# A change to a kernel

A Trainium2 kernel in raw Bass. Each change is traced through the code before it is run; then its result is given, and at the end why.

## The inputs

The reference program's inputs, by name, type and shape:

~~~text
x: float32 [4, 256, 128]
cond_1024: float32 [4, 128]
L0_cond_W_mod: float32 [128, 768]
L0_cond_b_mod: float32 [768]
L0_cond_W_qkv: float32 [128, 3072]
L0_cond_W_out: float32 [1024, 128]
L0_cond_b_out: float32 [128]
L0_cond_W1: float32 [128, 512]
L0_cond_b1: float32 [512]
L0_cond_W2: float32 [512, 128]
L0_cond_b2: float32 [128]
L1_cond_w_norm1: float32 [128]
L1_cond_t1_w1: float32 [128, 128]
L1_cond_t1_b1: float32 [128]
L1_cond_t1_w2: float32 [128, 256]
L1_cond_t1_b2: float32 [256]
L1_cond_w_norm2: float32 [128]
L1_cond_t2_w1: float32 [128, 128]
L1_cond_t2_b1: float32 [128]
L1_cond_t2_w2: float32 [128, 256]
L1_cond_t2_b2: float32 [256]
L1_cond_wq: float32 [128, 128]
L1_cond_bq: float32 [128]
L1_cond_wk: float32 [128, 128]
L1_cond_bk: float32 [128]
L1_cond_wv: float32 [128, 128]
L1_cond_bv: float32 [128]
L1_cond_wo: float32 [128, 128]
L1_cond_bo: float32 [128]
L1_cond_w_gate: float32 [128, 512]
L1_cond_w_up: float32 [128, 512]
L1_cond_w_down: float32 [512, 128]
L2_cond_wi: float32 [128, 128]
L2_cond_ni: float32 [128]
L2_cond_wf: float32 [128, 128]
L2_cond_nf: float32 [128]
L2_cond_wg: float32 [128, 128]
L2_cond_ng: float32 [128]
L2_cond_wo: float32 [128, 128]
L2_cond_no_: float32 [128]
L2_cond_gn: float32 [128]
L2_cond_wm1: float32 [1024, 128]
L2_cond_nm1: float32 [128]
L2_cond_wm2: float32 [128, 512]
L2_cond_nm2: float32 [512]
L2_cond_wa0: float32 [128, 128]
L2_cond_na0: float32 [128]
L2_cond_wa1: float32 [1152, 128]
L2_cond_na1: float32 [128]
L2_cond_wa2: float32 [128, 576]
L2_cond_na2: float32 [576]
L2_cond_wa3: float32 [768, 128]
L2_cond_ba3: float32 [768]
L2_cond_na3: float32 [128]
L2_cond_wr: float32 [768]
L2_cond_wa4: float32 [768, 768]
L2_cond_ba4: float32 [768]
L2_cond_na4: float32 [768]
L3_cond_norm_g: float32 [128]
L3_cond_norm_b: float32 [128]
L3_cond_Wq: float32 [128, 128]
L3_cond_bq: float32 [128]
L3_cond_Wk: float32 [128, 128]
L3_cond_bk: float32 [128]
L3_cond_Wv: float32 [128, 128]
L3_cond_bv: float32 [128]
L3_cond_emb_W: float32 [128, 256]
L3_cond_emb_b: float32 [256]
L3_cond_sn_g: float32 [128]
L3_cond_sn_b: float32 [128]
L3_cond_out_W: float32 [128, 128]
L3_cond_out_b: float32 [128]
~~~

## The kernel

This version passes the check below. Parts that the changes do not touch are left out, as marked.

~~~python
import concourse.bass as bass
import numpy as np
from concourse import mybir
from contextlib import ExitStack
F32 = mybir.dt.float32
BF16 = mybir.dt.bfloat16
F32R = mybir.dt.float32r
ALU = mybir.AluOpType
ACT = mybir.ActivationFunctionType
AX = mybir.AxisListType.X
P = 128
NB, SEQ = 4, 256
QT = SEQ // P
TT_ = NB * QT
TOK = NB * SEQ
H = 16
DH0, DH1 = 64, 8
INNER = H * DH0
# ... lines 19 to 23 left out
def columns(sizes):
    at, n = {}, 0
    for name, size in sizes:
        at[name] = (n, n + size)
        n += size
    return at, n
# ... lines 30 to 42 left out
QUANT = [("wa0", P * P), ("wa1", 2 * ADA * P), ("wa2", ADA * P), ("wa3", OUT6 * P), ("wa4", OUT6 * OUT6),
         ("wi", P * P), ("wf", P * P), ("wg", P * P), ("wo", P * P), ("wm1", 2 * FF * P), ("wm2", FF * P)]
QI = {name: n for n, (name, _) in enumerate(QUANT)}
SUMS = [("wa0", 0, P), ("wa1", 0, 768), ("wa1", 768, 2 * ADA), ("wa2", 0, 6 * P), ("wa3", 0, OUT6)]
# ... lines 47 to 53 stand in the diff
        sems = {}
        def S(name):
            if name not in sems:
                sems[name] = ctx.enter_context(nc.semaphore(name))
            return sems[name]
# ... lines 59 to 67 left out
        ident = tabs[:, slice(*TAB["ident"])]
# ... lines 69 to 71 left out
        def part(t, at, name, a=0, b=None):
            s, e = at[name]
# ... lines 74 to 78 left out
        xT = sb("xT", [P, TOK])
        big = sb("big", [P, 4 * TOK])
# ... lines 81 to 90 left out
        def views(area, *named):
            found, n = [], 0
            for shape in named:
                size = int(np.prod(shape))
# ... lines 95 to 103 left out
        nmax = sb("nmax", [P, NB * H // 8, QT, 8])
        rrec = sb("rrec", [P, 2, H])
# ... lines 106 to 110 left out
        qmx = xn[:, 0, :]
        km = sb("km", [P, NB])
        ks = sb("ks", [P, NB])
# ... lines 114 to 125 stand in the diff
        VW = 168
        qk, turned, vz, oT, a4row, a4use = views(area[:, LAYER1_END:], (2, 2 * P), (2 * P,), (TT_, VW), (4, SEQ), (OUT6,), (OUT6,))
        qT, kT, vs, pT = views(area[:, :], (2, 8 * SEQ), (2, 8 * SEQ), (2, QT * INNER), (4, QT * SEQ))
        prob, aT = views(big[:, :], (4, QT * SEQ), (8 * SEQ,))
# ... lines 130 to 133 left out
        par, fT, fTm = views(area[:, :], (NB, OUT6), (TOK,), (TT_, P))
        U_AT = NB * OUT6 + TOK + TT_ * P
# ... lines 136 to 139 left out
        junk, qi, qiT, hq, hqT = views(areab[:, 2 * JUNK_AT:], (2, FF), (3, TT_, P), (3, TOK), (QT, FF), (2, 4, P))
        CTX_AT = JUNK_AT + (2 * FF + 2 * 3 * TOK + QT * FF + 2 * 4 * P) // 2
# ... lines 142 to 151 left out
        junk1, = views(areab[:, 2 * (LAYER1_END + 6 * P + TT_ * VW + 4 * SEQ):], (2, FF))
# ... lines 153 to 158 left out
        bank = [ctx.enter_context(nc.psum_tensor(f"bank{i}", [P, 512], F32)) for i in range(8)]
        bankb = [b[:, :].bitcast(BF16) for b in bank]
        block = ctx.enter_context(nc.Block())
        def row_bc(r, n):
            return r.unsqueeze(1).to_broadcast([r.shape[0], n, r.shape[1]])
# ... lines 164 to 193 left out
        NH = NB * H
        LAG = 14
        STEPS = NH + 22
# ... lines 197 to 199 left out
        PAIRS = NB * H // 2
# ... lines 201 to 222 left out
        def octet(i, offset):
            return at_step(i, offset, 8, NH // 8)
        def quad(i, offset):
            return at_step(i, offset, 4, NH // 4)
        def out_tile(i, offset):
            return [2 * b + q for q in range(QT) for b in at_step(i, offset + q, H, NB)]
        QKV_STEP, ROPE_STEP, HIGH_STEP, LOW_STEP, PART_STEP = (1, 3), (2, 4), (7, 8), (8, 9), (9, 10, 11, 12)
        def of_batch(i, steps):
            b, j = i // H + 1, i % H
            return [len(steps) * b + n for n, at in enumerate(steps) if at == j and b < NB]
        def shared_uses():
            uses = [("qkv", t) for t in range(QT)] + [("part", n) for n in range(4)]
            for i in range(STEPS):
                uses += [("max", o) for o in octet(i, MAX_TURN)]
                uses += [("qkv", t) for t in of_batch(i, QKV_STEP)]
                uses += [("part", n) for n in of_batch(i, PART_STEP)]
# ... lines 239 to 243 left out
        SHARED_TAKEN = {"qkv": "a1_qkv", "part": "a1_taken", "max": "a1_mTs", "out": "a1_norm", "att": "a1_aT",
# ... lines 245 to 248 left out
            use = SHARED.index((kind, n))
            return (SHARED_TAKEN[SHARED[use - 2][0]], SHARED[use - 2][1] + 1) if use >= 2 else ("xT", 2 * NB + 2)
        def parts_of(i, low, dt):
# ... lines 252 to 257 stand in the diff
               "wr": a4[0][:, 0:OUT6], "wa4": a4[2][:, 0:OUT6]}
        DST = {"wa0": a4[2], "wa1": a4[2], "wa2": a4[2], "wa3": a4[0], "wa4": params}
        def m1_bank(u):
# ... lines 261 to 267 stand in the diff
            return parts_of(i, 1, F32R)
        def rope_of(i, b):
            return tab_[:, 4 * i + b % 2 * QT:4 * i + b % 2 * QT + QT, :].rearrange("p t (h d) -> p (t h) d", d=DH1)
        @block.sync
# ... lines 272 to 292 left out
        def _(pool):
# ... lines 294 to 297 left out
            pool.tensor_tensor(rstd[:, :], rstd[:, :], halves[:, 0:TT_], ALU.pow).then_inc(S("n0a_rstd"), 1)
            def batch_rstd(b):
                pool.wait_ge(S("a0_variance"), b + 1)
                pool.tensor_tensor(rstd[:, 0:QT], rstd[:, 0:QT], halves[:, 0:QT], ALU.pow).then_inc(S("a0_rstd"), 1)
# ... lines 302 to 307 stand in the diff
                    r = dev2[:, n, 4 * half:4 * half + 4]
                    if tag in STATS:
                        pool.wait_ge(S("stats"), nth(STATS, tag, half))
                        pool.tensor_scalar(r, mv[:, 4 * half:4 * half + 4, 1], eps, None, ALU.add
# ... lines 312 to 320 left out
            def whole_weights(name, lo=0, hi=None):
                j = QI[name]
                r = AC if name == "wa2" else P
                src = wa2s[:, :] if name == "wa2" else part(w2s, W2, name)
                dst = wa2q[:, :] if name == "wa2" else part(w2q, W2, name)
                src, dst = src[:, lo:hi], dst[:, lo:hi]
                pool.tensor_scalar(src, src, wscale[0:r, j:j + 1], MAGIC, ALU.mult, ALU.add).then_inc(S("wq_step"), 1)
                pool.wait_ge(S("wq_step"), steps[0] + 1)
                pool.tensor_scalar(src, src, MAGIC, 1.0, ALU.subtract, ALU.min).then_inc(S("wq_step"), 1)
                pool.wait_ge(S("wq_step"), steps[0] + 2)
                steps[0] += 2
                return pool.tensor_scalar(dst, src, -1.0, None, ALU.max)
# ... lines 333 to 370 left out
        def _(act):
            def acti(o, i, f, **kw):
                return nc.scalar.activation(o, i, f, **kw)
            act.wait_ge(S("col_in"), 16)
            acti(silu_c[:, :], part(cols, COL, "c"), ACT.Silu).then_inc(S("silu_c"), 1)
            def modulated(tag, half, scale, bias, f=ACT.Identity):
                act.wait_ge(S("normed_T"), nth(NORMS, tag, half))
                for b in (2 * half, 2 * half + 1):
                    acti(xT[:, b * SEQ:(b + 1) * SEQ], bank[6 + half][:, (b % 2) * SEQ:(b % 2 + 1) * SEQ],
                         f, scale=scale(b), bias=bias(b)).then_inc(S("xT"), 1)
            def squares(tag, half, src, into):
# ... lines 382 to 384 left out
                for t in half_of(half):
                    m = acti(into[:, half, (t % 4) * P:(t % 4 + 1) * P], src(t), ACT.Square,
# ... lines 387 to 391 left out
            def take_unit(i):
                b, j = i // UNITS, i % UNITS
                act.wait_ge(S("a0_unit"), i + 1)
                src = bank[unit_bank(i)][:, :]
                if j < 4:
                    acti(qT[:, b % 2, 2 * j:2 * j + 2, :], src.rearrange("p (c q) -> p c q", c=2), ACT.Copy,
                         scale=float(DH0) ** -0.5).then_inc(S("a0_qv"), 1)
                elif j >= 8:
                    u = j - 8
                    acti(vs[:, b % 2, u // 2, u % 2 * 512:(u % 2 + 1) * 512], src, ACT.Copy).then_inc(S("a0_qv"), 1)
            def exponents(n):
# ... lines 403 to 405 left out
                for q in range(QT):
                    e = acti(prob[:, n % 4, q, :], bank[n % 4][:, q * SEQ:(q + 1) * SEQ], ACT.Exp,
                             bias=nmax0[:, n % 4, q:q + 1], accum_out=rsum0[:, n % 4, q:q + 1])
                e.then_inc(S("a0_exp"), 1)
            def take_outputs0(p):
                act.wait_ge(S("a0_PV"), p + 1)
                acti(aT[:, p % 8, :], bank[6][:, 0:SEQ], ACT.Copy).then_inc(S("a0_aT"), 1)
            def weight_sum(n):
# ... lines 414 to 421 left out
                acti(absolute[0:r, 0:hi - lo], w, ACT.Abs, accum_out=wsum[0:r, n:n + 1]).then_inc(S("wsum"), 1)
# ... lines 423 to 441 left out
            for i in range(2):
                acti(hid1[:, i, :], bank[3][:, 4 * i:4 * i + 4], ACT.Silu,
# ... lines 444 to 446 left out
            for u in range(8):
                act.wait_ge(S("m0_hmm"), u + 1)
                j, half = u % 4, u // 4
                acti(big[:, j * TOK + half * 512:j * TOK + half * 512 + 512], bank[u][:, :], ACT.Gelu,
# ... lines 451 to 453 left out
            act.wait_ge(S("ada_cols"), 1)
            modulated("n1a", 0, lambda b: ada1[:, 0, b:b + 1], lambda b: ada1[:, 1, b:b + 1])
            act.wait_ge(S("x_ready"), 2)
            squares("n1a", 1, lambda t: xs[:, t, :], junk1)
            modulated("n1a", 1, lambda b: ada1[:, 0, b:b + 1], lambda b: ada1[:, 1, b:b + 1])
            def high_parts(m):
                b, i = m // 2, m % 2
                act.wait_ge(S("a1_rope"), QT * (b + 1))
                if b >= 1:
# ... lines 463 to 470 stand in the diff
                high_parts(m)
            for n in range(4):
                take_part(n)
            act.wait_ge(S("adr_in"), 16)
            acti(SRC["wa0"], SRC["wa0"], ACT.Silu).then_inc(S("silu_row"), 1)
            def ada_square(name):
                n, width = list(ADA_DEVIATIONS).index(name), ADA_DEVIATIONS[name]
                acti(a4[1][:, 0:width], SRC[name], ACT.Square, accum_out=a4s[:, 2:3]).then_inc(S("ada_square"), 1)
            def ada_result(name, s):
# ... lines 480 to 482 left out
                acti(DST[name][:, lo:hi], bank[7][0:NB, 0:hi - lo], ACT.Copy, scale=a4s[:, 5:6]
                     ).then_inc(S("ada_piece"), 1)
            def weave(i):
                if i == WEAVE["wa2"] - 1:
                    act.wait_ge(S("ada_piece"), ada_pieces("wa2"))
                    acti(a4[0][:, 0:ADA], a4[2][:, 0:ADA], ACT.Silu).then_inc(S("silu_row"), 1)
# ... lines 489 to 504 left out
            def exponents1(n):
                act.wait_ge(S("a1_ST"), n + 1)
                if n >= 6:
                    act.wait_ge(S("a1_PV"), (n - 6) // 4 + 1)
                acti(pT1[n % 6], bank[2 + n % 2][:, :], ACT.Exp).then_inc(S("a1_exp"), 1)
            def take_max(o):
                act.wait_ge(S("a1_mT"), o + 1)
                acti(mT[:, o % 2, :], bank[shared_bank("max", o)][:, 0:SEQ], ACT.Copy).then_inc(S("a1_mTs"), 1)
            def take_values(g):
# ... lines 514 to 516 left out
                acti(oT[:, g % 4, :], bank[4][:, 0:SEQ], ACT.Copy).then_inc(S("a1_o"), 1)
            def take_outputs(half):
                act.wait_ge(S("a1_aTmm"), half + 1)
                acti(aT1[half], bank[shared_bank("att", half)][:, :], ACT.Copy).then_inc(S("a1_aT"), 1)
# ... lines 521 to 531 stand in the diff
                    high_parts(m)
                for n in of_batch(i - 1, PART_STEP):
                    take_part(n)
                if i == ATT_TAKE:
                    take_outputs(0)
                weave(i)
            def take_par(pieces):
                for k in pieces:
                    act.wait_ge(S("par_mm"), k + 1)
                    acti(par[:, k // 2, k % 2 * 384:(k % 2 + 1) * 384], bank[2 + k % 3][:, 0:384], ACT.Copy
# ... lines 542 to 548 left out
            for u in range(8):
                act.wait_ge(S("m1_mm"), 2 * u + 1)
                j, half = u % 4, u // 4
                acti(big[:, j * TOK + half * 512:j * TOK + half * 512 + 512], bank[m1_bank(2 * u)][:, :],
# ... lines 553 to 555 left out
            def turned(k):
                name, half = WHOLE[k]
                act.wait_ge(S("whole_T"), k + 1)
                acti(qiT[:, PLACE[name], half * 512:half * 512 + 512], bankb[6 + k % 2][:, 0:512],
                     ACT.Copy).then_inc(S("whole_Ts"), 1)
            def product(n, dst, f):
                name, half = WHOLE[n]
                act.wait_ge(S("h2_mm"), n + 1)
                for t in half_of(half):
                    m = acti(dst[:, t, :], two(n)[:, t % 4, :], f, scale=am2[:, half, PLACE[name], t % 4:t % 4 + 1])
# ... lines 566 to 569 left out
            for k in (1, 3, 5):
                name, half = WHOLE[k]
                act.wait_ge(S("l2_scale"), half + 1)
                for t in range(4):
                    o = u3[:, half, PLACE[name], t, :]
                    m = acti(o, o, ACT.Copy, scale=qs[:, half, PLACE[name], t:t + 1])
                m.then_inc(S("h2_scaled"), 1)
            def forgets_T(half):
                act.wait_ge(S("h2_fT"), half + 1)
                acti(fT[:, half * 512:half * 512 + 512], bank[half][:, :], ACT.Copy).then_inc(S("h2_fTs"), 1)
# ... lines 580 to 605 left out
            def hidden_squares(t):
# ... lines 607 to 609 left out
                m = acti(junk[:, t % 2, :], big[:, t * FF:(t + 1) * FF], ACT.Square,
# ... lines 611 to 615 left out
            def hidden_turned(t):
                act.wait_ge(S("m2_hqT"), t + 1)
                acti(hqT[:, t % 2, :, :], bankb[t % 2][:, 0:512], ACT.Copy).then_inc(S("m2_hqTs"), 1)
            act.wait_ge(S("squared"), 2 * len(SQUARED) - 2)
            for t in range(2 * TT_):
                if t < TT_:
                    act.wait_ge(S("m2_mm"), t + 1)
                    acti(big[:, t * FF:(t + 1) * FF], bank[2 * (t % 2) + 2][:, :], ACT.Silu,
# ... lines 624 to 627 left out
                if 0 <= r < TT_ and r % 2 == 0:
                    act.wait_ge(S("l2_scale"), 7 + r // 4)
                    acti(hidn[:, r, :], hidn[:, r, :], ACT.Copy, scale=qs[:, r // 4, 1, r % 4:r % 4 + 1]
# ... lines 631 to 635 left out
            for half in range(2):
                act.wait_ge(S("l3_kmm"), half + 1)
                acti(fT[:, half * 512:half * 512 + 512], bank[half][:, :], ACT.Identity,
                     bias=part(cols, COL, "bk3")).then_inc(S("l3_k"), 1)
            for b in range(NB):
                act.wait_ge(S("l3_kmax"), b // 2 + 1)
                acti(fT[:, b * SEQ:(b + 1) * SEQ], fT[:, b * SEQ:(b + 1) * SEQ], ACT.Exp, bias=km[:, b:b + 1],
                     accum_out=ks[:, b:b + 1]).then_inc(S("l3_kexp"), 1)
            def exp_queries(half):
                act.wait_ge(S("l3_qsub"), half + 1)
                h4 = slice(4 * half, 4 * half + 4)
                acti(ta[:, h4, :], ta[:, h4, :], ACT.Exp).then_inc(S("l3_qexp"), 1)
            exp_queries(0)
            for half in range(2):
                act.wait_ge(S("l3_kT"), half + 1)
                acti(tb[:, 4 * half:4 * half + 4, :], two(half), ACT.Copy).then_inc(S("l3_kt"), 1)
            exp_queries(1)
            for half in range(2):
                act.wait_ge(S("l3_qT"), half + 1)
                acti(xT[:, half * 512:half * 512 + 512], bank[3 + half][:, :], ACT.Copy).then_inc(S("l3_q"), 1)
                act.wait_ge(S("l3_y"), half + 1)
                acti(ta[:, 4 * half:4 * half + 4, :], two(half), ACT.Copy).then_inc(S("l3_ys"), 1)
# ... lines 658 to 660 left out
        def _(pe):
            mm = nc.tensor.matmul
# ... lines 663 to 665 left out
            for j in range(6):
                m = mm(bank[0][:, 4 * j:4 * j + 4], part(w0s, W0, "mod", j * P, (j + 1) * P), silu_c[:, :],
# ... lines 668 to 670 left out
            for b in range(NB):
                for g in range(2):
                    o = (b % 2) * 2 * P + g * P
                    m = mm(bank[1 + b // 2][:, o:o + P], silu_rep[:, b, :],
# ... lines 675 to 685 left out
            def unit(i):
# ... lines 687 to 695 left out
                to, rhs = bank[unit_bank(i)], xT[:, b * SEQ:(b + 1) * SEQ]
                if j < 8:
                    pe.wait_ge(S("wq0_in" if j < 4 else "wk0_in"), 16)
                    for cc in range(2):
                        at = (j // 4) * INNER + (2 * (j % 4) + cc) * P
                        m = mm(to[:, cc * SEQ:(cc + 1) * SEQ], part(w0s, W0, "qkv", at, at + P), rhs,
                               start=True, stop=True)
                else:
                    pe.wait_ge(S("wv0_in"), 16)
                    u = j - 8
                    m = mm(to[:, :], xT[:, b * SEQ + u // 2 * P:b * SEQ + (u // 2 + 1) * P],
# ... lines 707 to 709 left out
            def pair_scores(p):
# ... lines 711 to 715 left out
                for q in range(QT):
                    for a in range(2):
                        r = slice(a * DH0, (a + 1) * DH0)
                        m = mm(bank[(2 * p + a) % 4][:, q * SEQ:(q + 1) * SEQ], qT[r, b % 2, c, q * P:(q + 1) * P],
# ... lines 720 to 722 left out
            def turn0(n):
# ... lines 724 to 728 left out
                for k in range(QT):
                    for q in range(QT):
                        m = nc.tensor.transpose(bank[4 + n % 2][:, k * SEQ + q * P:k * SEQ + (q + 1) * P],
                                                prob[:, n % 4, q, k * P:(k + 1) * P], ident)
                m.then_inc(S("a0_T"), 1)
            def pair_values(p):
# ... lines 735 to 739 left out
                for k in range(QT):
                    for a in range(2):
                        n = 2 * p + a
                        m = mm(bank[6][a * DH0:(a + 1) * DH0, 0:SEQ], vs[:, b % 2, k, (2 * c + a) * DH0:(2 * c + a + 1) * DH0],
                               pT[:, n % 4, k, :], start=(k == 0), stop=(k == QT - 1))
                m.then_inc(S("a0_PV"), 1)
            def result(b):
# ... lines 747 to 752 left out
                for q in range(QT):
                    for c in range(8):
                        m = mm(bank[7][:, q * P:(q + 1) * P], aT[:, c, q * P:(q + 1) * P],
# ... lines 756 to 778 left out
            for n, (name, lo, hi) in enumerate(SUMS):
                j = QI[name]
                m = mm(bank[5][:, j:j + 1], ones[:, :], wsum[:, n:n + 1], start=(lo == 0),
# ... lines 782 to 784 left out
            for i in range(2):
                m = mm(bank[3][:, 4 * i:4 * i + 4], part(w1s, W1, ("t1w1", "t2w1")[i]), part(cols, COL, "c"),
# ... lines 787 to 789 left out
            for i in range(2):
                for half in range(2):
                    m = mm(bank[4][:, 8 * i + 4 * half:8 * i + 4 * half + 4],
# ... lines 793 to 795 left out
            for half in range(2):
                m = mm(bank[4][:, 16 + 4 * half:20 + 4 * half], part(w3s, W3, "emb", half * P, (half + 1) * P),
# ... lines 798 to 802 left out
            def down_half(tag, w, at, name, half, to, ready):
                pe.wait_ge(S(ready[0]), ready[1])
                for t in half_of(half):
                    for j in range(4):
                        m = mm(two(to)[:, t % 4, :], big[:, j * TOK + t * P:j * TOK + (t + 1) * P],
                               part(w, at, name, j * P, (j + 1) * P), start=(j == 0), stop=(j == 3))
                m.then_inc(S(tag), 1)
            for u in range(8):
# ... lines 811 to 814 left out
                m = mm(bank[u][:, :], part(w0s, W0, "w1", j * P, (j + 1) * P), xT[:, half * 512:half * 512 + 512],
# ... lines 816 to 825 left out
            def qkv1(t):
                pe.wait_ge(S("xT"), 2 * NB + t // QT + 1)
                to = to_shared("qkv", t)
                mm(to[:, 0:3 * P], xT[:, t * P:(t + 1) * P], part(w1s, W1, "qkv"), start=True, stop=True
                   ).then_inc(S("a1_qkvmm"), 1)
            def turn_part(n):
                b, i, c = n // 4, n // 2 % 2, n % 2
                pe.wait_ge(S("a1_lo"), 2 * b + i + 1)
                to = to_shared("part", n)
                for g in range(2):
                    for t in range(QT):
                        m = nc.tensor.transpose(to[:, g * SEQ + t * P:g * SEQ + (t + 1) * P],
# ... lines 838 to 852 stand in the diff
                to = to_shared("max", o)
                for q in range(QT):
# ... lines 855 to 870 stand in the diff
                if g >= 1:
                    pe.wait_ge(S("a1_o"), g)
                for k in range(QT):
                    for n in range(4 * g, 4 * g + 4):
                        at = n % H * (DH1 + 1)
                        m = mm(bank[4][head_rows(n), 0:SEQ], vz[:, n // H * QT + k, at:at + 32],
                               pT1[n % 6][:, k * SEQ:(k + 1) * SEQ], start=(k == 0), stop=(k == QT - 1))
                m.then_inc(S("a1_PV"), 1)
            def turn_values(n):
                b, q = n // QT, n % QT
                pe.wait_ge(S("a1_o"), 4 * b + 4)
                to = to_shared("out", n)
                for g in range(4):
                    m = nc.tensor.transpose(to[:, g * P:(g + 1) * P], oT[:, g, q * P:(q + 1) * P], ident)
                m.then_inc(S("a1_oT"), 1)
            pe.wait_ge(S("msel"), 1)
# ... lines 887 to 900 left out
            def ada_product(name, s):
# ... lines 902 to 907 left out
                for ch in range(n):
                    m = mm(bank[7][0:NB, 0:hi - lo], a4T[0:r, ch, :], ada_weight(name, ch, lo, hi),
# ... lines 910 to 918 left out
            def turn_outputs(half):
                pe.wait_ge(S("a1_norm"), 4 * half + 4)
                to = to_shared("att", half)
                for t in half_of(half):
                    m = nc.tensor.transpose(to[:, (t % 4) * P:(t % 4 + 1) * P], att1[:, t, :], ident)
                m.then_inc(S("a1_aTmm"), 1)
            def outputs(half):
                pe.wait_ge(S("a1_aT"), half + 1)
                to = to_shared("wo", half)
                for t in half_of(half):
                    m = mm(to[:, (t % 4) * P:(t % 4 + 1) * P], aT1[half][:, (t % 4) * P:(t % 4 + 1) * P],
                           part(w1s, W1, "wo"), start=True, stop=True)
                m.then_inc(S("a1_ymm"), 1)
            for i in range(STEPS):
                for o in octet(i, MAX_TURN):
                    turn_max(o)
                if i < NH:
                    scores1(i)
                if 0 <= i - LAG < NH:
                    scores_less_max(i - LAG)
                for t in of_batch(i, QKV_STEP):
                    qkv1(t)
                for n in of_batch(i, PART_STEP):
# ... lines 942 to 951 left out
            def par_products(pieces):
                for k in pieces:
# ... lines 954 to 956 left out
                    mm(bank[2 + k % 3][:, 0:384], part(tabs, TAB, "sel", b * P, (b + 1) * P)[0:NB, :],
# ... lines 958 to 964 left out
            for u in range(16):
# ... lines 966 to 980 left out
                m = mm(bank[m1_bank(u)][:, :], part(w1s, W1, "up" if up else "gate", j * P, (j + 1) * P),
# ... lines 982 to 995 left out
            def whole_product(k, to):
                name, half = WHOLE[k]
                pe.wait_ge(S("whole_Ts"), k + 1)
                for t in half_of(half):
                    m = mm(two(to)[:, t % 4, :], qiT[:, PLACE[name], t * P:(t + 1) * P], part(w2q, W2, name),
# ... lines 1001 to 1003 left out
            def half_T(done, src, half, to):
                for t in half_of(half):
                    m = nc.tensor.transpose(two(to)[:, t % 4, :], src(t), ident)
# ... lines 1007 to 1027 left out
            def hidden_product(t):
# ... lines 1029 to 1032 left out
                for s in range(2):
                    m = mm(bank[2 * (t % 2) + 2 + s][:, :], qiT[:, 0, t * P:(t + 1) * P],
# ... lines 1035 to 1040 left out
            for t in range(TT_ + 1):
# ... lines 1042 to 1049 left out
                if t >= 1:
                    r = t - 1
                    pe.wait_ge(S("m2_hqTs"), r + 1)
                    for c in range(4):
                        m = mm(two(6 + r // 4)[:, r % 4, :], hqT[:, r % 2, c, :], part(w2q, W2, "wm2", c * P, (c + 1) * P),
# ... lines 1055 to 1059 left out
            for half in range(2):
                pe.wait_ge(S("xT"), 4 * NB + 2 * half + 2)
                mm(bank[half][:, :], part(w3s, W3, "qkv", 2 * P, 3 * P), xT[:, half * 512:half * 512 + 512],
                   start=True, stop=True).then_inc(S("l3_kmm"), 1)
            for t in range(TT_):
                mm(bank[2 + t // 2][:, (t % 2) * 2 * P:(t % 2 + 1) * 2 * P], xT[:, t * P:(t + 1) * P],
# ... lines 1066 to 1069 left out
            def contexts(half):
                pe.wait_ge(S("l3_kt"), half + 1)
                pe.wait_ge(S("l3_v"), half + 1)
                for b in (2 * half, 2 * half + 1):
                    for k in range(QT):
                        m = mm(two(2 + 3 * half)[:, b, :], tb[:, b * QT + k, :], big[:, (b * QT + k) * P:(b * QT + k + 1) * P],
# ... lines 1076 to 1098 left out
        def _(dve):
# ... lines 1100 to 1164 left out
            def worths(tag, half, at, n, weight, step):
                wait_dev(tag, half)
                after(step)
                r = dev2[:, dev_index(tag), 4 * half:4 * half + 4].unsqueeze(1).to_broadcast([P, n, 4])
                a, q = am2[:, half, at:at + n, :], qs[:, half, at:at + n, :]
                link(tt(a, top2[:, half, at:at + n, :], r))
# ... lines 1171 to 1173 left out
                V.scalar_tensor_tensor(a, a, 1.0 / 127.0, wclip[:, QI[weight]:QI[weight] + n].unsqueeze(2)
                                       .to_broadcast([P, n, 4]), ALU.mult, ALU.mult).then_inc(S("l2_scale"), 1)
# ... lines 1176 to 1181 left out
            def residual(half, src, at, j, ready, n):
                dve.wait_ge(S(ready), n)
                for t in half_of(half):
                    m = V.scalar_tensor_tensor(ta[:, t, :], src[:, t % 4, :], am2[:, half, at, t % 4:t % 4 + 1],
                                               par_of(t, j), ALU.mult, ALU.mult)
                after(mark(m))
                h4 = slice(4 * half, 4 * half + 4)
# ... lines 1189 to 1191 left out
            V.tensor_copy(silu_rep[:, :, :], silu_c[:, :].unsqueeze(2).to_broadcast([P, NB, P])).then_inc(S("silu_rep"), 1)
# ... lines 1193 to 1208 left out
            link(tt(mod0[:, :, :], bank[0][:, 0:24].rearrange("p (j b) -> p j b", b=NB),
                    part(cols, COL, "b_mod").unsqueeze(2).to_broadcast([P, 6, NB]), ALU.add))
# ... lines 1211 to 1233 left out
            def worth0(p):
                dve.wait_ge(S("a0_exp"), 2 * p + 2)
                at = 2 * p % 4
                V.reciprocal(rrec0[:, at:at + 2, :], rsum0[:, at:at + 2, :]).then_inc(S("a0_rec"), 1)
# ... lines 1238 to 1291 left out
            link(tt(wclip[:, :], bank[5][:, 0:len(QUANT)], part(tabs, TAB, "inv_n")))
# ... lines 1293 to 1295 left out
            link(tt(ada1[:, 0:2, :], bank[4][:, 0:8].rearrange("p (j b) -> p j b", b=NB),
                    part(cols, COL, "t1b2").unsqueeze(2).to_broadcast([P, 2, NB]), ALU.add))
            link(tt(ada1[:, 2:4, :], bank[4][:, 8:16].rearrange("p (j b) -> p j b", b=NB),
                    part(cols, COL, "t2b2").unsqueeze(2).to_broadcast([P, 2, NB]), ALU.add))
            for i, w in ((0, "wn1"), (2, "wn2")):
                link(ts(ada1[:, i, :], ada1[:, i, :], 1.0, part(cols, COL, w), ALU.add, ALU.mult))
            link(tt(emb3[:, :, :], bank[4][:, 16:24].rearrange("p (j b) -> p j b", b=NB),
                    part(cols, COL, "embb").unsqueeze(2).to_broadcast([P, 2, NB]), ALU.add))
# ... lines 1304 to 1307 left out
            def mlp_out(half):
                dve.wait_ge(S("m0_ymm"), half + 1)
                h4 = slice(4 * half, 4 * half + 4)
# ... lines 1311 to 1318 left out
            def table(t, name, lo, hi):
                return part(tabs, TAB, name, t % QT * 2 * DH1, (t % QT + 1) * 2 * DH1)\
                    .rearrange("p (i d) -> p i d", i=2)[:, :, lo:hi].unsqueeze(2).to_broadcast([P, 2, H, hi - lo])
# ... lines 1322 to 1325 left out
            def take_qkv(t):
                dve.wait_ge(S("a1_qkvmm"), t + 1)
                src = bank[shared_bank("qkv", t)]
                tt(vz[:, t, 0:H * (DH1 + 1)].rearrange("p (h c) -> p h c", c=DH1 + 1)[:, :, 0:DH1],
                   src[:, 2 * P:3 * P].rearrange("p (h d) -> p h d", d=DH1),
                   part(rows, ROW, "bqkv1", 2 * P, 3 * P).rearrange("p (h d) -> p h d", d=DH1), ALU.add)
                tt(qk[:, t % 2, :], src[:, 0:2 * P], part(rows, ROW, "bqkv1", 0, 2 * P),
                   ALU.add).then_inc(S("a1_qkv"), 1)
            def rope(t):
                dve.wait_ge(S("a1_qkv"), t + 1)
                if t >= 4:
                    dve.wait_ge(S("a1_lo"), 2 * (t // QT - 1))
                tt(roped(t), heads(qk[:, t % 2, :], 0, 8), table(t, "cos", 0, 8))
                if t >= 1:
                    dve.wait_ge(S("a1_rope"), t)
                tt(heads(turned, 0, 4), heads(qk[:, t % 2, :], 4, 8), table(t, "sin", 0, 4))
                link(tt(heads(turned, 4, 8), heads(qk[:, t % 2, :], 0, 4), table(t, "sin", 4, 8)))
                tt(roped(t), roped(t), heads(turned, 0, 8), ALU.add).then_inc(S("a1_rope"), 1)
            def low_parts(m):
                b, i = m // 2, m % 2
                dve.wait_ge(S("a1_hi"), m + 1)
                tt(lo_of(i), rope_of(i, b).unsqueeze(2).to_broadcast([P, QT * H, 2, DH1]), hi_of(i, F32), ALU.subtract
                   ).then_inc(S("a1_lo"), 1)
            def top1(n):
                dve.wait_ge(S("a1_S"), n + 1)
                V.tensor_reduce(nmax[:, n // 8, :, n % 8], bank[n % 2][:, :].rearrange("p (q k) -> p q k", q=QT), AX,
                                ALU.max, negate=True).then_inc(S("a1_max"), 1)
            def max_parts(o):
# ... lines 1354 to 1357 left out
                src = nmax[:, o, :, :].unsqueeze(2).to_broadcast([P, QT, 8, 8])
                link(V.tensor_copy(both[:, :, :, :, 0], src))
                tt(both[:, :, :, :, 1], src, both[:, :, :, :, 0].bitcast(F32), ALU.subtract).then_inc(S("a1_nm"), 1)
            def normalise1(n):
# ... lines 1362 to 1366 left out
                tt(att1[:, n, :].rearrange("p (h d) -> p h d", d=DH1), o[:, :, 0:DH1],
                   rrec[:, n % 2, :].unsqueeze(2).to_broadcast([P, H, DH1])).then_inc(S("a1_norm"), 1)
            dve.wait_ge(S("vz_ones"), 1)
            V.tensor_copy(msel[:, :], part(tabs, TAB, "msel")).then_inc(S("msel"), 1)
# ... lines 1371 to 1428 left out
            def attention_out(half):
                dve.wait_ge(S("a1_ymm"), half + 1)
                h4 = slice(4 * half, 4 * half + 4)
# ... lines 1432 to 1435 left out
            for i in range(STEPS):
                for o in octet(i, MAX_PARTS):
                    max_parts(o)
                if i < NH:
                    top1(i)
                for t in of_batch(i - 1, QKV_STEP):
                    take_qkv(t)
                for t in of_batch(i - 1, ROPE_STEP):
                    rope(t)
                for m in of_batch(i, LOW_STEP):
# ... lines 1446 to 1456 left out
            def gated_hidden(u):
# ... lines 1458 to 1460 left out
                o = big[:, j * TOK + half * 512:j * TOK + half * 512 + 512]
                tt(o, o, bank[m1_bank(2 * u + 1)][:, :]).then_inc(S("m1_u"), 1)
            def mlp_out1(half):
                dve.wait_ge(S("m1_ymm"), half + 1)
                h4 = slice(4 * half, 4 * half + 4)
# ... lines 1466 to 1493 left out
            def gated(half):
                dve.wait_ge(S("h2_act"), 5 + half)
                h4 = slice(4 * half, 4 * half + 4)
                return mark(tt(fTm[:, h4, :], fTm[:, h4, :], row_bc(part(rows, ROW, "gn"), 4)))
            for half in range(2):
                dve.wait_ge(S("h2_act"), 3 + half)
                h4 = slice(4 * half, 4 * half + 4)
# ... lines 1501 to 1504 left out
                for b in (2 * half, 2 * half + 1):
                    V.tensor_tensor_scan(xT[:, b * SEQ:(b + 1) * SEQ], fT[:, b * SEQ:(b + 1) * SEQ],
                                         bank[2 + half][:, (b % 2) * SEQ:(b % 2 + 1) * SEQ], 0.0,
# ... lines 1508 to 1580 left out
            for half in range(2):
                h4, b2 = slice(4 * half, 4 * half + 4), slice(2 * half, 2 * half + 2)
                m = tt(batched(xs[:, h4, :]), batched(xs[:, h4, :]),
                       fTm[:, b2, :].unsqueeze(2).to_broadcast([P, 2, QT, P]), ALU.add)
# ... lines 1585 to 1591 left out
            def heads_of(half):
                return slice(half * 4 * H, (half + 1) * 4 * H)
            def by_head(v):
                return v.unsqueeze(2).to_broadcast([P, 4 * H, DH1])
            for half in range(2):
                hs = heads_of(half)
                for t in half_of(half):
                    dve.wait_ge(S("l3_qv"), t // 2 * 2 + 2)
                    src = bank[2 + t // 2][:, (t % 2) * 2 * P:(t % 2 + 1) * 2 * P]
                    tt(big[:, t * P:(t + 1) * P], src[:, P:2 * P], part(rows, ROW, "bqv3", P, 2 * P), ALU.add)
                    m = tt(ta[:, t, :], src[:, 0:P], part(rows, ROW, "bqv3", 0, P), ALU.add)
# ... lines 1603 to 1624 left out
            for half in range(2):
                dve.wait_ge(S("l3_omm"), half + 1)
                h4 = slice(4 * half, 4 * half + 4)
                link(tt(batched(ta[:, h4, :]), batched(two(half)),
                        cond[:, 2 * half:2 * half + 2, :].unsqueeze(2).to_broadcast([P, 2, QT, P])))
                tt(ta[:, h4, :], ta[:, h4, :], xs[:, h4, :], ALU.add).then_inc(S("result"), 1)
def shape_tables():
    at, n = columns(TABLES)
    t = np.zeros((P, n), np.float32)
    pos = np.arange(SEQ, dtype=np.float32)
    inv = (1.0 / (np.float32(10000.0) ** (np.arange(0, DH1, 2, dtype=np.float32) / np.float32(DH1)))).astype(np.float32)
    ang = (pos[:, None] * inv[None, :]).astype(np.float32)
    ang = np.concatenate([ang, ang], axis=1)
    cos, sin = np.cos(ang), np.sin(ang)
    sin[:, :DH1 // 2] *= -1.0
    scale = np.float32(DH1) ** np.float32(-0.5)
    for name, v in (("cos", cos), ("sin", sin)):
        both = np.stack([v * scale, v], axis=1)
        both = both.reshape(QT, P, 2 * DH1).transpose(1, 0, 2).reshape(P, -1)
        t[:, slice(*at[name])] = both
# ... lines 1645 to 1655 stand in the diff
    return t
def chunks(w):
    return w.reshape(-1, P, w.shape[1]).transpose(1, 0, 2).reshape(P, -1)
def kernel(**inputs):
    import concourse.bacc as _bacc
    from concourse.bass_utils import run_bass_kernel_spmd as _run
    a = {k: np.asarray(v) for k, v in inputs.items()}
# ... lines 1663 to 1665 left out
    w0 = np.concatenate([L(0, "W_mod"), L(0, "W_qkv"), chunks(L(0, "W_out")), L(0, "W1"), chunks(L(0, "W2"))], 1)
    w1 = np.concatenate([L(1, "t1_w1"), L(1, "t1_w2"), L(1, "t2_w1"), L(1, "t2_w2"), L(1, "wq"), L(1, "wk"),
                         L(1, "wv"), L(1, "wo"), L(1, "w_gate"), L(1, "w_up"), chunks(L(1, "w_down"))], 1)
    w2 = np.concatenate([L(2, "wa0").T, L(2, "wa1").T, L(2, "wa3").T, chunks(L(2, "wa4").T), L(2, "wi").T,
                         L(2, "wf").T, L(2, "wg").T, L(2, "wo").T, L(2, "wm1").T, chunks(L(2, "wm2").T)], 1)
    wa2 = L(2, "wa2").T.reshape(6, AC, P).transpose(1, 0, 2).reshape(AC, -1)
    w3 = np.concatenate([L(3, "Wq"), L(3, "Wv"), L(3, "Wk"), L(3, "out_W"), L(3, "emb_W")], 1)
    def col(v):
        return v.reshape(-1, P).T
    cols = np.concatenate([c.T, col(L(0, "b_mod")), col(L(0, "b1")), col(L(1, "t1_b1")), col(L(1, "t1_b2")),
# ... lines 1676 to 1679 left out
    rows = np.concatenate([bm[2 * P:3 * P], bm[5 * P:], L(0, "b_out"), L(0, "b2"), L(1, "bq"), L(1, "bk"),
                           L(1, "bv"), L(1, "bo"), L(2, "ni"), L(2, "nf"), L(2, "ng"), L(2, "no_"), L(2, "gn"),
                           L(2, "nm1"), L(2, "nm2"), L(3, "bq"), L(3, "bv"), L(3, "out_b"), c.reshape(-1)])
    shared = np.concatenate([L(2, n) for n in ("na0", "na1", "na2", "na3", "ba3", "wr", "na4", "ba4")])
    adr = np.concatenate([c, np.broadcast_to(shared, (NB, shared.size))], 1)
    arrays = {"x": a["x"].reshape(TOK, P), "w0": w0, "w1": w1, "w2": w2, "wa2": wa2, "w3": w3, "col": cols,
              "row": rows[None, :], "adr": adr, "tab": shape_tables()}
    arrays = {k: np.ascontiguousarray(v) for k, v in arrays.items()}
    nc = _bacc.Bacc("TRN2", target_bir_lowering=False, num_devices=1)
    args = [nc.dram_tensor(n, v.shape, F32, kind="ExternalInput").ap() for n, v in arrays.items()]
    out = nc.dram_tensor("out", (TOK, P), F32, kind="ExternalOutput").ap()
    cond_seq_kernel(nc, *args, out)
    r = _run(nc, [arrays], core_ids=[0])
    return r.results[0]["out"].reshape(NB, SEQ, P)
~~~

## The check

Each version is built for the chip and then run in the instruction-level simulator with its race detector on. The run must end, and the outputs must be finite and agree with the reference within bounds. A version can fail by a data race, a semaphore race, a deadlock, NaN or inf, wrong values, a read of memory that it has not written, or a refusal by the build. The simulator fills memory that was never written with NaN and refuses most reads of bytes that still belong to an earlier tile.

## Change 1, to the kernel above

~~~diff
--- before.py
+++ after.py
@@ -47,7 +47,7 @@
 SUMS += [("wa4", i * OUT6, (i + 1) * OUT6) for i in range(6)]
 SUMS += [("wi", 0, P), ("wf", 0, P), ("wg", 0, P), ("wo", 0, P), ("wm1", 0, 2 * FF), ("wm2", 0, FF)]
 TABLES = [("cos", QT * 2 * DH1), ("sin", QT * 2 * DH1), ("ident", P), ("blocks", P),
-          ("sel", NB * P), ("inv_n", 11), ("msel", 2 * P)]
+          ("sel", NB * P), ("inv_n", 11), ("msel", 8)]
 def cond_seq_kernel(nc, x, w0, w1, w2, wa2, w3, col, row, adr, tab, out):
     ctx = ExitStack()
     with ctx:
@@ -114,12 +114,13 @@
         def placed(name, shape, dt=F32):
             return ctx_area.enter_context(nc.sbuf_tensor(name, shape, dt))
         with ExitStack() as ctx_area:
-            qaT = placed("qaT", [P, 4, TOK], F32R)
-            kaT = placed("kaT", [P, 4, TOK], F32R)
+            qaT = placed("qaT", [P, 4, 2 * SEQ], F32R)
+            kaT = placed("kaT", [P, 4, 2 * SEQ], F32R)
+            kaM = placed("kaM", [P, H, SEQ], F32R)
             mT = placed("mT", [P, 2, SEQ], F32R)
             nmx = placed("nmx", [P, QT, P], F32R)
-            msel = placed("msel", [P, 2 * P], F32R)
-        LAYER1_END = 8 * TOK + 2 * SEQ + QT * P + 2 * P
+            msel = placed("msel", [P, 8], F32R)
+        LAYER1_END = 16 * SEQ + H * SEQ + 2 * SEQ + QT * P + 8
         AREA = H * SEQ + 8 * SEQ + QT * INNER + 3 * QT * SEQ + 2 * QT * SEQ + QT * INNER + 8 * SEQ
         area = sb("area", [P, AREA])
         areab = area[:, :].bitcast(BF16)
@@ -252,6 +253,9 @@
             t = qka[:, i].rearrange("p t (h r d) -> p (t h) r d", r=4, d=DH1)
             t = t[:, :, low::2, :] if i == 0 else t[:, :, 2 * low:2 * low + 2, :]
             return t.bitcast(dt) if dt is not F32 else t
+        def masked_key(n):
+            r = head_rows(n)
+            return kaM[r, n % H, :], kaT[r, n % H // 4, n // H % 2 * SEQ:(n // H % 2 + 1) * SEQ]
         def head_rows(n):
             return slice(32 * (n % 4), 32 * (n % 4) + 32)
         SRC = {"wa0": part(adrs, ADR, "c"), "wa1": a4[2][:, 0:P], "wa2": a4[0][:, 0:ADA], "wa3": a4[2][:, 0:P],
@@ -261,7 +265,7 @@
             return u if u < 8 else (u - 6) % 8
         def part_place(n):
             b, i, c = n // 4, n // 2 % 2, n % 2
-            return (qaT, kaT)[i][:, 2 * c:2 * c + 2, b * SEQ:(b + 1) * SEQ]
+            return (qaT, kaT)[i][:, 2 * c:2 * c + 2, b % 2 * SEQ:(b % 2 + 1) * SEQ]
         def hi_of(i, dt=F32R):
             return parts_of(i, 0, dt)
         def lo_of(i):
@@ -302,6 +306,7 @@
             for b in range(NB):
                 batch_rstd(b)
             pool.memset(vz[:, :, :], 1.0).then_inc(S("vz_ones"), 1)
+            pool.memset(kaM[:, :, :].bitcast(F32), 0.0).then_inc(S("kaM_zero"), 1)
             def deviation(tag, which=(0, 1)):
                 n, (eps, width) = dev_index(tag), DEVIATIONS[tag]
                 for half in which:
@@ -463,8 +468,18 @@
                     act.wait_ge(S("a1_part"), 4 * (b - 1) + 2 * (i + 1))
                 acti(hi_of(i), rope_of(i, b).unsqueeze(2).to_broadcast([P, QT * H, 2, DH1]), ACT.Copy
                      ).then_inc(S("a1_hi"), 1)
+            def mask_key(n):
+                if n < 4:
+                    act.wait_ge(S("kaM_zero"), 1)
+                if n >= H:
+                    act.wait_ge(S("a1_ST"), n - H + 1)
+                act.wait_ge(S("a1_taken"), 4 * (n // H) + 4)
+                dst, src = masked_key(n)
+                acti(dst, src, ACT.Copy).then_inc(S("a1_kM"), 1)
             def take_part(n):
                 act.wait_ge(S("a1_part"), n + 1)
+                if n >= 8:
+                    act.wait_ge(S("a1_ST"), 4 * (n - 4) - 16)
                 acti(part_place(n), bank[shared_bank("part", n)][:, :].rearrange("p (g t) -> p g t", g=2), ACT.Copy
                      ).then_inc(S("a1_taken"), 1)
             for m in range(2):
@@ -521,11 +536,17 @@
             def norm1b(half):
                 act.wait_ge(S("x_ready"), 3 + half)
                 squares("n1b", half, lambda t: xs[:, t, :], junk1)
+            for i in range(4):
+                mask_key(i)
             for i in range(STEPS):
                 for o in octet(i, MAX_TAKE):
                     take_max(o)
                 if 0 <= i - LAG < NH:
                     exponents1(i - LAG)
+                if i + 4 < H:
+                    mask_key(i + 4)
+                if H <= i + 1 < NH:
+                    mask_key(i + 1)
                 for g in quad(i, VALUES_TAKE):
                     take_values(g)
                 for m in of_batch(i, HIGH_STEP):
@@ -838,15 +859,15 @@
                                                 qka[:, i, t, (2 * c + g) * P:(2 * c + g + 1) * P], ident)
                 m.then_inc(S("a1_part"), 1)
             def scores1(n):
-                b, g, r = n // H, n % H // 4, head_rows(n)
-                pe.wait_ge(S("a1_taken"), 4 * b + 4)
+                g, at = n % H // 4, n // H % 2 * SEQ
+                pe.wait_ge(S("a1_kM"), n + 1)
                 if n < 2:
                     pe.wait_ge(S("x_ready"), 2)
                 else:
                     pe.wait_ge(S("a1_max"), n - 1)
                 for q in range(QT):
-                    m = mm(bank[n % 2][:, q * SEQ:(q + 1) * SEQ], qaT[r, g, b * SEQ + q * P:b * SEQ + (q + 1) * P],
-                           kaT[r, g, b * SEQ:(b + 1) * SEQ], start=True, stop=True)
+                    m = mm(bank[n % 2][:, q * SEQ:(q + 1) * SEQ], qaT[:, g, at + q * P:at + (q + 1) * P],
+                           kaM[:, n % H, :], start=True, stop=True)
                 m.then_inc(S("a1_S"), 1)
             def turn_max(o):
                 pe.wait_ge(S("a1_nm"), o + 1)
@@ -855,16 +876,15 @@
                     m = nc.tensor.transpose(to[:, q * P:(q + 1) * P], nmx[:, q, :].bitcast(F32), ident)
                 m.then_inc(S("a1_mT"), 1)
             def scores_less_max(n):
-                b, g, r = n // H, n % H // 4, head_rows(n)
+                g, at = n % H // 4, n // H % 2 * SEQ
                 pe.wait_ge(S("a1_mTs"), n // 8 + 1)
                 if n >= 2:
                     pe.wait_ge(S("a1_exp"), n - 1)
                 for k in range(QT):
                     to = bank[2 + n % 2][:, k * SEQ:(k + 1) * SEQ]
-                    mm(to, kaT[r, g, b * SEQ + k * P:b * SEQ + (k + 1) * P], qaT[r, g, b * SEQ:(b + 1) * SEQ],
-                       start=True, stop=False)
-                    m = mm(to, msel[r, g % 2 * P:(g % 2 + 1) * P],
-                           mT[r, n // 8 % 2, :], start=False, stop=True)
+                    mm(to, kaM[:, n % H, k * P:(k + 1) * P], qaT[:, g, at:at + SEQ], start=True, stop=False)
+                    m = mm(to, msel[:, n % 8:n % 8 + 1].to_broadcast([P, P]), mT[:, n // 8 % 2, :],
+                           start=False, stop=True)
                 m.then_inc(S("a1_ST"), 1)
             def values1(g):
                 pe.wait_ge(S("a1_exp"), 4 * g + 4)
@@ -1645,11 +1665,10 @@
     p = np.arange(P)
     t[:, slice(*at["ident"])] = np.eye(P)
     t[:, slice(*at["blocks"])] = (p[:, None] // DH1 == p[None, :] // DH1)
-    msel = np.zeros((P, 2, P), np.float32)
+    msel = np.zeros((P, 8), np.float32)
     for h in range(8):
-        at_row = 32 * (h % 4) + 2 * h
-        msel[at_row:at_row + 2, h // 4, :] = 1.0
-    t[:, slice(*at["msel"])] = msel.reshape(P, 2 * P)
+        msel[2 * h:2 * h + 2, h] = 1.0
+    t[:, slice(*at["msel"])] = msel
     t[:, slice(*at["inv_n"])] = np.array([1.0 / size for _, size in QUANT], np.float32)
     for b in range(NB):
         t[b, at["sel"][0] + b * P:at["sel"][0] + (b + 1) * P] = 1.0
~~~

### Trace

1. Hunks in order.
 - TABLES: `msel` goes from 256 to 8 columns.
 - Placement: `qaT`, `kaT` shrink from TOK=1024 to 512 columns per group. A new `kaM` is [P,16,256] F32R, `msel` is [P,8], and LAYER1_END changes.
 - `masked_key(n)`: rows `head_rows(n)` of `kaM` slot n%16, taken from `kaT`, half n//16%2.
 - `part_place`: the batch column becomes b%2.
 - Pool: memset of `kaM`, semaphore `kaM_zero`.
 - ACT: `mask_key` (waits kaM_zero, a1_ST, a1_taken; increments a1_kM). `take_part` gains an a1_ST wait for n>=8.
 - ACT loop: mask_key(0..3) before it, then mask_key(i+4) or mask_key(i+1) inside.
 - PE `scores1`: waits a1_kM, K=128, banks 0/1. PE `scores_less_max`: K=128, broadcast `msel`, banks 2/3.
 - Host table: `msel` is rebuilt.

2. Layout. `qaT` 4*512=2048 and `kaT` 2048 reach column 4096; `kaM` 4096 more reaches 8192; `mT` 512, `nmx` 256 and `msel` 8 reach 8968. The constant 16*256+16*256+512+256+8 is 8968 and agrees. The old end was 9216, so space shrinks, and the later views move down 248 columns. Nothing overlaps inside this list.

3. Does the early memset of `kaM` hit live layer-0 data? Columns 4096..8192 are layer 0's `kT` (`qT` takes 0..4096). The memset follows `batch_rstd(b)` for b=0..3, whose last wait is `a0_variance` >= 4. The adjacent `vz` memset at 8968+768=9736 falls inside `vs` (8192..12288), read by `pair_values`, and has the same gate. By name this variance is of the batch-3 attention result; the DVE lines that increment it are left out. Other users of these columns at that time are also in omitted lines. No fault shows here in the printed code.

4. Does the eight-column `msel` pick the right rows? In `max_parts` the source is broadcast to [P,QT,8,8] with a final pair, so a column of `nmx` is 16*a+2*h+part, repeated for a=0..7. After the transpose, head h of an octet sits at rows 2h and 2h+1 with a=0. `msel[2 * h:2 * h + 2, h] = 1.0` selects exactly those; the other 126 rows are finite and multiplied by zero. Head n uses column n%8 and `mT` slot n//8%2, as octets require.

5. New operands. `msel[:, n % 8:n % 8 + 1].to_broadcast([P, P])` has element step 0 in the free dimension, and its partitions come from dim 0, as the Trainium skill's SBUF page demands. The memset writes `kaM` through a F32 bitcast while the matmul reads F32R; zero has the same bits in both. The Trainium skill does not say whether a producer check exists for F32R, so a small build risk remains.

6. Masking. In slot n%16 only rows `head_rows(n)` are ever copied, and n and n+16 have the same rows, so the rest stays zero. K=128 therefore yields only that head's 32-row product. Zero rows meet `qaT[:, g, ...]`, all written by the two parts of q. mask_key(0) waits `a1_taken` >= 4, so both parts of k have landed as well.

7. Reuse of a `kaM` slot. mask_key(16) runs at ACT step 15 with a1_ST >= 1, so scores_less_max(0), the last reader, is done. mask_key(28) runs at step 27 with a1_ST >= 13: head 12 is done. `act.wait_ge(S("a1_ST"), n - H + 1)` closes this.

8. Could that wait cycle? PE step 14 issues scores_less_max(0) and needs a1_kM >= 15, from mask_key(14) at ACT step 10. PE step 16 needs mask_key(16), from ACT step 15, which needs PE step 14. PE stays ahead of what ACT needs, and no cycle forms in these lines.

9. Reuse of `qaT` halves. take_part(n) with b=2 overwrites batch 0's columns. For n=9: b=2, i=0, c=1, so it writes `qaT[:, 2:4, 0:256]`. Batch 0 heads 8..15 read these groups, last in scores_less_max(15), so a1_ST must be 16. The new wait gives 4*(9-4)-16 = 4. For n=8 it gives 0 where 8 is needed.

10. Is the shortfall closed by other waits? `PART_STEP` is (9,10,11,12), and ACT calls `of_batch(i - 1, PART_STEP)`. Part 8 runs at i=26, part 9 at i=27. At i=26 exponents1(12) has already waited a1_ST >= 13, which covers part 8. At i=27 exponents1(13) has waited a1_ST >= 14, so heads 0..13 are done, not 14 or 15. `a1_part` >= 10 comes from PE step 26, where PE has reached only scores_less_max(12).

11. What of PE's side? scores_less_max(14) is PE step 28 and reads `qaT[:, 3, 0:256]`. Its step first runs scores1(28), which waits a1_kM >= 29, incremented by mask_key(28) at ACT step 27. That instruction precedes take_part(9) in the same ACT step. Its other waits are a1_mTs >= 2 and a1_exp >= 13, both met earlier. Thus after mask_key(28), the PE read for head 14 and the ACT write of part 9 over the same bytes proceed with no wait between them. A take_values call may lie between on ACT, but values for g=3 need a1_exp 16, from step 29, so at step 27 it can wait only for an earlier quad.

12. Head 15 is worse in value. PE step 29 runs scores1(29), which needs mask_key(29) from ACT step 28, after take_part(9) was issued. Its `qaT` operand is therefore batch 2's queries while `kaM` slot 15 holds batch 0's key. Batch 0, head 15 is scored with wrong queries on every schedule.

13. Last trips: part 13 at ACT step 43 has wait 4*9-16=20 and needs 32; exponents1(29) gives 30. Heads 30 and 31 of batch 1 suffer the same way. `kaT` parts 10, 11 overwrite columns that only mask_key reads on ACT, at steps up to 11; scores1(15) waits a1_kM >= 16 for those reads, and exponents1(14) at step 28 waits a1_ST >= 15, which follows it on PE, so they close.

14. Weighing: the `qaT` overwrite at part 9 is the fault. Head 14 has an unordered read and write of the same SBUF bytes, which the race detector should meet before any output is compared; wrong values from head 15 would follow. A build refusal over the bitcast memset or the broadcast stationary is a lesser possibility. The forecast is a data race on `qaT`.

Verdict before the run: it fails with a data race (chance of passing: 4 in 100).

### Result

The version failed with a data race.

~~~text
RaceCondition: Single-core race (core 0)
READ(qaT) without proper synchronization with prior op WRITE(qaT) which is Activation instruction #312, but this READ is only synchronized with Activation instructions through #311.
Prior Instruction I-955 : ACT Activation wait:S[a1_ST]>=4 out=[dt.float32r@qaT_set+1024:[[2048, 128], [512, 2], [1, 256]]] in=[dt.float32@bank6_set:[[512, 128], [1, 512]], 0, 1, 0] func=ActivationFunctionType.Copy  update:S[a1_taken]++1
Current Instruction I-3197 :  PE Matmult wait:S[a1_exp]>=13 out=[dt.float32@bank2_set:[[512, 128], [1, 256]]] in=[dt.float32r@qaT_set+1536:[[2048, 128], [1, 256]], dt.float32r@kaM_set+3584:[[4096, 128], [1, 128]]] start_tensor_calc=True stop_tensor_calc=False tile_size=(128, 128) tile_position=(0, 0) 
~~~

## Trying a fix

Step 11 found this. I-955, wait `a1_ST` >= 4, offset 1024, is `take_part(9)`; I-3197, wait `a1_exp` >= 13, offset 1536, `kaM` offset 3584, is `scores_less_max(14)`. Waiting for 16 would block `mask_key(29)`, so batch 2's queries need a third slot.

~~~diff
--- before.py
+++ after.py
@@ -115,5 +115,5 @@
             return ctx_area.enter_context(nc.sbuf_tensor(name, shape, dt))
         with ExitStack() as ctx_area:
-            qaT = placed("qaT", [P, 4, 2 * SEQ], F32R)
+            qaT = placed("qaT", [P, 4, 3 * SEQ], F32R)
             kaT = placed("kaT", [P, 4, 2 * SEQ], F32R)
             kaM = placed("kaM", [P, H, SEQ], F32R)
@@ -121,5 +121,5 @@
             nmx = placed("nmx", [P, QT, P], F32R)
             msel = placed("msel", [P, 8], F32R)
-        LAYER1_END = 16 * SEQ + H * SEQ + 2 * SEQ + QT * P + 8
+        LAYER1_END = 20 * SEQ + H * SEQ + 2 * SEQ + QT * P + 8
         AREA = H * SEQ + 8 * SEQ + QT * INNER + 3 * QT * SEQ + 2 * QT * SEQ + QT * INNER + 8 * SEQ
         area = sb("area", [P, AREA])
@@ -266,5 +266,5 @@
         def part_place(n):
             b, i, c = n // 4, n // 2 % 2, n % 2
-            return (qaT, kaT)[i][:, 2 * c:2 * c + 2, b % 2 * SEQ:(b % 2 + 1) * SEQ]
+            return (qaT, kaT)[i][:, 2 * c:2 * c + 2, b % (3 - i) * SEQ:(b % (3 - i) + 1) * SEQ]
         def hi_of(i, dt=F32R):
             return parts_of(i, 0, dt)
@@ -860,5 +860,5 @@
                 m.then_inc(S("a1_part"), 1)
             def scores1(n):
-                g, at = n % H // 4, n // H % 2 * SEQ
+                g, at = n % H // 4, n // H % 3 * SEQ
                 pe.wait_ge(S("a1_kM"), n + 1)
                 if n < 2:
@@ -877,5 +877,5 @@
                 m.then_inc(S("a1_mT"), 1)
             def scores_less_max(n):
-                g, at = n % H // 4, n // H % 2 * SEQ
+                g, at = n % H // 4, n // H % 3 * SEQ
                 pe.wait_ge(S("a1_mTs"), n // 8 + 1)
                 if n >= 2:
~~~

Batch 2's queries get unused columns; batch 3 reuses batch 0's, where part 12 already waits for `a1_ST` >= 16, head 15's count. No wait is added, so no new cycle. `LAYER1_END` becomes 9992, and the later views likely end at 14664 of 14848 columns. The risk is the shift: `kaM` now reaches column 9216 and the tail views move up 1024, perhaps onto live bytes in left-out lines. Chance of passing: 73 in 100.

The patched version passed the check.

The check confirms the third slot: batch 2 overwrites no queries, and batch 3's parts 12 and 13 wait for 16 and 20 where batch 0 needs 8 and 16; the version was not run on a chip. It cures the fault with no added wait. "need a third slot" is too strong: taking the parts later is possible on paper. It gives up 1024 saved columns, leaving `LAYER1_END` 776 above the original 9216. The view total rests on left-out lines.

## Why change 1 failed

The deciding rule is in the Trainium skill's overview: engines synchronize only through semaphores. Before the change `qaT` held TOK columns, one place per batch, so no part overwrote queries and no such wait was needed.

A chip is harmed too: `scores_less_max(15)` follows `scores1(29)` on PE, which waits for `mask_key(29)`, queued behind part 9 on ACT, so it reads batch 2's queries (wrong values: not run).

The trace in hindsight. The forecast was right, and steps 9 to 11 decided it. In the failing version part 13 also waits for 20 and needs 32, with 30 guaranteed. The patched version has neither step 12's fault nor step 13's: batch 2 takes the third place, and batch 3 takes batch 0's place, so batch 1's queries are never overwritten.

Step 5's doubt about the bitcast memset and the broadcast `msel` is settled for the builder, since the program was built and ran. Step 3 rests on left-out `a0_variance` lines, and step 4 on the left-out definition of `both`.

To carry over. When a per-batch buffer is cut to two halves, compute for each overwrite the count its last reader gives on the other engine, compare it with the new wait's number, and check that the step at which it waits lets that count arrive.
